# AdaLN transformer block with linear attention and a top-two expert layer

A Trainium2 kernel in raw Bass, and a series of changes to it. Each change is traced through the code, then its result is given.

The kernel computes the modulation rows from `c_t`, then takes 32 token tiles through normalisation, ReLU linear attention, projection and a second normalisation, one slot of a static loop per stage, and ends with a shared expert and eight routed experts with two chosen per token. Each engine and the SP queue runs its own program, and most matmul operands are held as fp16 high and low halves whose products are summed in PSUM. Tiles pass through small rings in SBUF, and `h2_d`, `h2t_d`, `mod_d`, `gab_d` and `gb_d` carry rows through DRAM. Routed tokens are listed into slots, gathered by `slot_token`, multiplied by the gate row that `slot_batch` selects, and added into `out` by an indirect DMA. Ordering between engines comes from explicit semaphores: compute steps add 1, DMAs add 16, and each consumer waits for a count.

## The inputs

The reference program's inputs, by name, type and shape:

~~~text
L0_attn_x: float32 [4, 1024, 512]
L0_attn_w_qkv: float32 [1536, 512]
L0_attn_w_proj: float32 [512, 512]
L0_attn_b_proj: float32 [512]
L0_ffn_gate_w: float32 [8, 512]
L0_ffn_router_bias: float32 [8]
L0_ffn_W1: float32 [8, 512, 352]
L0_ffn_W3: float32 [8, 512, 352]
L0_ffn_W2: float32 [8, 352, 512]
L0_ffn_sw1: float32 [704, 512]
L0_ffn_sw3: float32 [704, 512]
L0_ffn_sw2: float32 [512, 704]
L0_c: float32 [4, 512]
L0_wmod: float32 [512, 3072]
~~~

## The kernel

This version passes the check below. Parts that the changes do not touch are left out, as marked.

~~~python
from contextlib import ExitStack
import concourse.bass as bass
from concourse import mybir
F32 = mybir.dt.float32
F16 = mybir.dt.float16
I32 = mybir.dt.int32
U32 = mybir.dt.uint32
ALU = mybir.AluOpType
ACT = mybir.ActivationFunctionType
AX = mybir.AxisListType
P = 128
B, N, C = 4, 1024, 512
HEAD = 32
T = B * N
TILES = T // P
BT = N // P
KC = C // P
E, TOP = 8, 2
INTER = 352
SHARED = 704
SH_TILES = 6
SH_HALF = SHARED - 5 * P
SLOT_TILES = (T * TOP + E * (P - 1)) // P
SLOTS = SLOT_TILES * P
SCALE = 64.0
VK_SCALE = 1.0 / SCALE ** 3
GRP = 4
VKW = P + 4
IT = 3
LN_EPS, DEN_EPS, SUM_EPS = 1e-5, 1e-15, 1e-12
SA, CA = range(2)
GAB, SB, CB = range(3)
UP_COLS = KC * 2 * SHARED
SH_COLS = UP_COLS + SH_TILES * C
PIECE = SH_COLS // TILES
LAG = BT + 1
TAIL = LAG + 3
STEPS_PER_SLOT = 2
TAIL_STEPS = STEPS_PER_SLOT * TAIL
CHUNKS = TILES // 2
EARLY_STEPS = SH_TILES * CHUNKS
X_RING, QT_RING, HT_RING, XR_RING, X2_RING, H2T_RING, STAGE_RING, W_RING = 4, 10, 3, 2, 3, 3, 6, 4
G_RING, GB_RING, Y_RING = 4, 3, 3
WP = 2 * KC + 3
W13_COLS = KC * 2 * 2 * INTER
W_COLS = W13_COLS + IT * 2 * C
CONSTS = 5
SPLITS_FIRST = {-2: (4,), -1: (6,), 0: (10, 11)}
SPLITS_LAST = {-2: (5,), -1: (7, 8, 9)}
PAIR_RING = 4
TURNS_FROM = TAIL_STEPS + 11
LISTED = 3
PICKED = 4
BIG = 1e30
LIST_STEP = TURNS_FROM + TILES + 2
LAST_PIECES = 6
SHARED_PIECES = (E - 1) * WP
TAIL_PIECES = TAIL
VK_OPS = 6
MODS = 6
class Parts:
    pass
def at_least(eng, sem, count):
    if count > 0:
        eng.wait_ge(sem, count)
def ring_use(i, ring):
    return 16 * (i // ring + 1)
def ring_uses(total, j, ring):
    return 16 * len(range(j, total, ring))
def split_matmul(nc, out, lhs, rhs, first, last):
    (lh, ll), (rh, rl) = lhs, rhs
    nc.tensor.matmul(out, lh, rh, start=first, stop=False, skip_group_check=True)
    nc.tensor.matmul(out, lh, rl, start=False, stop=False, skip_group_check=True)
    return nc.tensor.matmul(out, ll, rh, start=False, stop=last, skip_group_check=True)
def rows_of(dram, i):
    return dram[i * P:(i + 1) * P, :]
def tile(i):
    return 0 <= i < TILES
# ... lines 79 to 86 left out
def spread(first, last, step, steps):
    return range(first + (last - first) * step // steps, first + (last - first) * (step + 1) // steps)
def w_turn(q):
# ... lines 90 to 93 left out
    return range(0)
def wp_turn(s):
    b, k = (s - 5) // BT, (s - 5) % BT
    if BT < s <= TILES and k < KC:
        return ((b, k),) if b else ()
    return ((0, 0),) if s == 7 else ((0, 1),) if s == 8 else ((0, 2), (0, 3)) if s == 9 else ()
def down_due(q):
    return q >= SH_TILES and q % SH_TILES == 0
def add_due(q):
    return q >= SH_TILES and q % SH_TILES == 1
def list_turn(q):
    return range(q - TURNS_FROM, q - TURNS_FROM + 1) if tile(q - TURNS_FROM) else range(0)
def step_width(j):
    return P if j < SH_TILES - 1 else SH_HALF
def sync_program(nc, m, sp):
    def load_x(i):
        if tile(i):
            at_least(sp, m.cen_done, i - X_RING + 1)
            sp.dma_start(m.xb[:, i % X_RING, :], rows_of(m.x, i)).then_inc(m.x_loaded[i % X_RING], 16)
    def load_sh(i):
        if tile(i):
            at_least(sp, m.s_lo, i - 1)
            sp.dma_start(m.sstage[:, i % 2, :], m.sh_flat[:, i * PIECE:(i + 1) * PIECE]).then_inc(m.s_loaded[i % 2], 16)
    def turn_h(i):
        if tile(i):
            sp.wait_ge(m.h_lo, i + 1)
            at_least(sp, m.q_done, i - HT_RING + 1)
            sp.dma_start_transpose(m.ht[:, i % HT_RING, :, :], m.hl[:, i % 2, :, :].rearrange("p s n -> p (s n)")).then_inc(m.ht_loaded[i % HT_RING], 16)
    def turn_o(t):
        if tile(t):
            sp.wait_ge(m.o_lo, t + 1)
            at_least(sp, m.y_done, t - 1)
            sp.dma_start_transpose(m.ot[:, t % 2, :, :], m.ol[:, t % 2, :, :].rearrange("p s n -> p (s n)")).then_inc(m.ot_loaded[t % 2], 16)
    def turn_h2(t):
        if tile(t):
# ... lines 129 to 133 left out
            sp.dma_start_transpose(m.h2t[:, t % H2T_RING, :, :], rows).then_inc(m.h2t_loaded[t % H2T_RING], 16)
            sp.dma_start(rows_of(m.h2_d, t), rows).then_inc(m.hl2_stored[t % 2], 16)
    def load_xr(t):
        if tile(t):
            at_least(sp, m.xg_done, t - XR_RING + 1)
            sp.dma_start(m.xr[:, t % XR_RING, :], rows_of(m.x, t)).then_inc(m.xr_loaded[t % XR_RING], 16)
    def store_x2(t):
        if tile(t):
            sp.wait_ge(m.x2_done, t + 1)
            sp.dma_start(rows_of(m.out, t), m.x2[:, t % X2_RING, :]).then_inc(m.x2_stored[t % X2_RING], 16)
    def store_h2t(t):
        if tile(t):
            sp.wait_ge(m.h2t_loaded[t % H2T_RING], ring_use(t, H2T_RING))
            sp.dma_start(m.h2t_d[t], m.h2t[:, t % H2T_RING, :, :].rearrange("p j n -> p (j n)")).then_inc(m.h2t_stored[t % H2T_RING], 16)
    def load_rows_f(b):
        at_least(sp, m.h_done, 8 * b - 8)
        for r, src in ((SA, m.mod_d[b, 0:C]), (CA, m.mod_d[b, C:2 * C])):
            sp.dma_start(m.rows_f[:, b % 2, r, :], src.partition_broadcast(P)).then_inc(m.rows_f_loaded[b % 2], 16)
    def load_rows_b(b):
        at_least(sp, m.h2_done, 8 * b - 8)
        at_least(sp, m.wp_mul, KC * b)
        sp.dma_start(m.rows_ga[:, :], m.mod_d[b, 2 * C:3 * C].partition_broadcast(P)).then_inc(m.rows_b_loaded[b % 2], 16)
        for r, src in ((GAB, m.gab_d[b, :]), (SB, m.mod_d[b, 3 * C:4 * C]), (CB, m.mod_d[b, 4 * C:5 * C])):
            sp.dma_start(m.rows_b[:, b % 2, r, :], src.partition_broadcast(P)).then_inc(m.rows_b_loaded[b % 2], 16)
    def load_wp(b, k):
        p = KC * b + k
        at_least(sp, m.wp_lo, p - 1)
        sp.dma_start(m.wp_raw[:, p % 2, :], m.wproj_t[k * P:(k + 1) * P, :]).then_inc(m.wp_loaded[p % 2], 16)
# ... lines 162 to 164 left out
        at_least(sp, m.up_done, SH_TILES * (n - 1))
        for u in range(2):
            t = 2 * n + u
            sp.wait_ge(m.h2t_stored[t % H2T_RING], ring_use(t, H2T_RING))
            sp.dma_start(m.s_ht[:, n % 2, u, :, :].rearrange("p j n -> p (j n)"), m.h2t_d[t]).then_inc(m.s_ht_loaded[n % 2], 16)
    def shared_step(q):
        n, j = q // SH_TILES, q % SH_TILES
        if j == 1:
            load_h(n + 1)
        if j == 2 and n == 1:
            sp.wait_ge(m.s_gb_loaded, 48)
            sp.dma_start(m.out[T:T + P, :], m.s_gb[:, 0, :]).then_inc(m.spare_stored, 16)
        if j == 4 and n in (BT // 2 + 1, BT + 1):
            b = n // (BT // 2) + 1
            sp.wait_ge(m.s_t1_done, BT * (b - 1))
            sp.wait_ge(m.spare_stored, 16)
            sp.dma_start(m.s_gb[:, b % 2, :], m.mod_d[b, 5 * C:6 * C].partition_broadcast(P)).then_inc(m.s_gb_loaded, 16)
    sp.dma_start(m.ct[:, :, :], m.c_t.rearrange("(k p) b -> p k b", p=P)).then_inc(m.c_loaded, 16)
    load_x(0)
    for k in range(KC):
        sp.dma_start(m.wmod[:, k, 0:2 * C], m.wmod_d[k * P:(k + 1) * P, 0:2 * C]).then_inc(m.wmod_loaded[k], 16)
    for n in range(KC):
        sp.dma_start(m.stage[:, n, :], m.pieces[n][0]).then_inc(m.stage_loaded[n], 16)
    load_x(1)
    load_x(2)
    for s in range(-3, TILES + TAIL):
        t = s - LAG
        if s >= -1:
            load_x(s + 4)
        load_sh(s)
        if 8 <= s <= 9:
            load_wp(0, s - 6)
        if s > 9:
            for b, k in wp_turn(s + 1):
                load_wp(b, k)
        if s == TILES - 1:
            sp.wait_ge(m.ht_loaded[(TILES - 1) % HT_RING], ring_use(TILES - 1, HT_RING))
            load_h(0)
        store_x2(t - 2)
        store_h2t(t - 3)
        if s == 1:
            sp.wait_ge(m.mod_copied, 2)
            sp.dma_start(m.mod_d[:, 0:2 * C], m.mod[:, 0:2 * C]).then_inc(m.mod_stored, 16)
            sp.wait_ge(m.mod_stored, 16)
        if s == 6:
            sp.wait_ge(m.mod_step, 12)
            sp.dma_start(m.mod_d[:, 2 * C:6 * C], m.mod[:, 2 * C:6 * C]).then_inc(m.mod_stored, 16)
            sp.dma_start(m.gab_d, m.gate_tmp[:, 0:C]).then_inc(m.mod_stored, 16)
            sp.dma_start(m.gb_d, m.mod[:, 5 * C:6 * C]).then_inc(m.mod_stored, 16)
            sp.wait_ge(m.mod_stored, 64)
            sp.wait_ge(m.stage_lo, len(m.pieces) + 1)
            load_rows_b(0)
            load_xr(0)
            for k in (0, 1):
                load_wp(0, k)
        turn_h(s + 2)
        if s < TILES and s % BT == 2 and s // BT + 1 < B:
            load_rows_f(s // BT + 1)
        if BT < s < TILES and s % BT == 4:
            load_rows_b(s // BT)
        if s >= LAG:
            load_xr(t + 1)
        turn_o(t)
        turn_h2(t - 2)
        if s == TILES:
            sp.wait_ge(m.cen_done, TILES)
            sp.wait_ge(m.h_done, TILES)
            for b in range(2):
                sp.dma_start(m.s_gb[:, b, :], m.mod_d[b, 5 * C:6 * C].partition_broadcast(P)).then_inc(m.s_gb_loaded, 16)
            sp.dma_start(m.bias[:, :], m.router_bias.partition_broadcast(P)).then_inc(m.s_gb_loaded, 16)
        if s >= TILES:
            for r in range(STEPS_PER_SLOT):
# ... lines 237 to 250 left out
def gpsimd_program(nc, m, pool):
    steps = 0
    def step(instruction):
        nonlocal steps
        steps += 1
        instruction.then_inc(m.consts, 1)
        pool.wait_ge(m.consts, steps)
    def deviation(i):
        if tile(i):
            pool.wait_ge(m.stat, 3 * i + 3)
            pool.tensor_tensor(m.rstd[:, i % 4, :], m.rstd[:, i % 4, :], m.minus_half[:, :], ALU.pow).then_inc(m.rstd_done, 1)
    def shift(i):
        if tile(i):
            pool.wait_ge(m.scaled, i + 1)
            at_least(pool, m.h_lo, i - 1)
            pool.tensor_tensor(m.h[:, i % 2, :], m.cen[:, i % 2, :], m.rows_f[:, (i // BT) % 2, SA, :], ALU.add).then_inc(m.h_done, 1)
    def deviation2(t):
        if tile(t):
            pool.wait_ge(m.stat2, 3 * t + 3)
            pool.tensor_tensor(m.rstd2[:, t % 2, :], m.rstd2[:, t % 2, :], m.minus_half[:, :], ALU.pow).then_inc(m.rstd2_done, 1)
    def shift2(t):
        if tile(t):
            pool.wait_ge(m.scaled2, t + 1)
            at_least(pool, m.h2_lo, t - 1)
            pool.tensor_tensor(m.h2[:, t % 2, :], m.cen2[:, t % 2, :], m.rows_b[:, (t // BT) % 2, SB, :], ALU.add).then_inc(m.h2_done, 1)
# ... lines 276 to 282 left out
    def o_low(t):
        if tile(t):
            pool.wait_ge(m.o_hi, t + 1)
            pool.tensor_tensor(m.ol[:, t % 2, 1, :], m.o_sb[:, t % 2, :], m.ol[:, t % 2, 0, :], ALU.subtract).then_inc(m.o_lo, 1)
# ... lines 287 to 292 left out
    def add_shared(n):
        for u in range(2):
            t = 2 * n + u
            pool.wait_ge(m.s_t1_done, t + 1)
            pool.wait_ge(m.x2_stored[t % X2_RING], ring_use(t, X2_RING))
            pool.indirect_dma_start(m.out, bass.IndirectOffsetOnAxis(ap=m.row_no[:, t:t + 1], axis=0), m.s_sum[:, u, :], None,
                                    compute_op=ALU.add).then_inc(m.shared_added[u], 16)
    step(pool.memset(m.minus_half[:, :], -0.5))
    step(pool.memset(m.v_sb[:, :, 0, :, P:P + 1], SCALE))
    step(pool.memset(m.v_sb[:, :, 1, :, P:P + 1], 0.0))
    for s in range(-3, TILES + TAIL):
# ... lines 304 to 321 left out
        add_bias(t)
        for b, k in wp_turn(s):
            wp_scale(b, k)
        o_low(t)
# ... lines 326 to 344 left out
    pool.tensor_copy(m.values[:, :, :, 0], m.token_no[:, :].unsqueeze(1).to_broadcast([P, TOP, TILES])).then_inc(m.r_consts, 1)
    pool.iota(m.spare_row[:, :], [[1, 1]], base=T, channel_multiplier=1, allow_small_or_imprecise_dtypes=True).then_inc(m.r_consts, 1)
    def gather(t):
        if t < SLOT_TILES:
            r = t % G_RING
            at_least(pool, m.xt_loaded[r], 16 * (t // G_RING))
            pool.indirect_dma_start(m.g[r][:, :], None, m.h2_d,
                                    bass.IndirectOffsetOnAxis(ap=m.slot_token[:, t:t + 1], axis=0)).then_inc(m.gathered[r], 16)
    def gather_gate(t):
        if t < SLOT_TILES:
            r = t % GB_RING
            at_least(pool, m.ey_ready, t - GB_RING + 1)
            pool.indirect_dma_start(m.gbr[r][:, :], None, m.gb_d,
                                    bass.IndirectOffsetOnAxis(ap=m.slot_batch[:, t:t + 1], axis=0)).then_inc(m.gbr_loaded[r], 16)
    def scatter(t):
        pool.wait_ge(m.ey_ready, t + 1)
        at_least(pool, m.scattered, 16 * t)
        pool.indirect_dma_start(m.out, bass.IndirectOffsetOnAxis(ap=m.slot_row[:, t:t + 1], axis=0), m.y[:, t % Y_RING, :], None,
                                compute_op=ALU.add).then_inc(m.scattered, 16)
    for q in range(TAIL_STEPS, EARLY_STEPS):
        if add_due(q):
            add_shared(q // SH_TILES - 1)
    pool.wait_ge(m.listed, 1)
    pool.wait_ge(m.w_lo, E * WP)
    gather(0)
    gather(1)
    pool.wait_ge(m.s_t1_done, 3 * BT)
    gather_gate(0)
    pool.wait_ge(m.at_lo, EARLY_STEPS)
    gather(2)
    gather(3)
    gather_gate(1)
    gather_gate(2)
    gather(4)
    add_shared(CHUNKS - 1)
    pool.wait_ge(m.spare_stored, 16)
    for j in range(2):
        pool.wait_ge(m.shared_added[j], 16 * CHUNKS)
    for t in range(SLOT_TILES):
        scatter(t)
# ... lines 385 to 387 left out
def vector_program(nc, m, v):
    def stats(i):
        if tile(i):
# ... lines 391 to 395 left out
            at_least(v, m.scaled, i - 3)
            v.tensor_scalar(m.rstd[:, i % 4, :], m.mv[:, i % 4, 1:2], LN_EPS, None, ALU.add).then_inc(m.stat, 1)
    def centre(i):
        if tile(i):
            if i % BT == 0 and i:
                v.wait_ge(m.rows_f_loaded[(i // BT) % 2], 32 * ((i // BT - 1) // 2 + 1) if (i // BT) % 2 else 32 * (i // BT // 2))
            v.wait_ge(m.stat, 3 * i + 2)
# ... lines 403 to 405 left out
    def h_low(i):
        if tile(i):
            v.wait_ge(m.h_hi, i + 1)
            v.tensor_tensor(m.hl[:, i % 2, 1, :], m.h[:, i % 2, :], m.hl[:, i % 2, 0, :], ALU.subtract).then_inc(m.h_lo, 1)
    def k_low(i):
        if tile(i):
            v.wait_ge(m.k_hi, i + 1)
            v.scalar_tensor_tensor(out=m.k_sb[:, i % 2, 1, :], in0=m.ps_k[:, :], scalar=0.0, in1=m.k_sb[:, i % 2, 0, :],
                                   op0=ALU.max, op1=ALU.subtract).then_inc(m.k_lo, 1)
    def v_low(i):
        if tile(i):
            v.wait_ge(m.v_hi, i + 1)
            v.tensor_tensor(m.v_sb[:, i % 2, 1, :, 0:P], m.ps_v[:, :].rearrange("p (g n) -> p g n", g=GRP),
                            m.v_sb[:, i % 2, 0, :, 0:P], ALU.subtract).then_inc(m.v_lo, 1)
    def q_low(i):
        if tile(i):
            v.wait_ge(m.q_hi, i + 1)
            v.scalar_tensor_tensor(out=m.qt[:, i % QT_RING, 1, :, :], in0=m.ps_q[:, :, :], scalar=0.0, in1=m.qt[:, i % QT_RING, 0, :, :],
                                   op0=ALU.max, op1=ALU.subtract).then_inc(m.q_lo, 1)
# ... lines 425 to 434 left out
    def vk_low(b):
        v.wait_ge(m.vk_part, VK_OPS * b + 5)
        v.tensor_tensor(m.vk[:, b % 2, 1, :, :], m.vk_tmp[:, :, :], m.vk[:, b % 2, 0, :, :], ALU.subtract).then_inc(m.vk_part, 1)
# ... lines 438 to 443 left out
    def divide(t):
        if tile(t):
            v.wait_ge(m.o_done, t + 1)
            v.tensor_scalar(m.den[:, :, :, :], m.ps_o[:, :, 0:2 * VKW].rearrange("p b (g n) -> p b g n", g=2)[:, :, :, P:VKW],
                            DEN_EPS, None, ALU.add).then_inc(m.div, 1)
            v.wait_ge(m.div, 4 * t + 1)
            v.reciprocal(m.den[:, :, :, :], m.den[:, :, :, :]).then_inc(m.div, 1)
# ... lines 451 to 465 left out
    def stats2(t):
        if tile(t):
# ... lines 468 to 472 left out
            at_least(v, m.scaled2, t - 1)
            v.tensor_scalar(m.rstd2[:, t % 2, :], m.mv2[:, t % 2, 1:2], LN_EPS, None, ALU.add).then_inc(m.stat2, 1)
    def centre2(t):
        if tile(t):
# ... lines 477 to 482 left out
    def h2_low(t):
        if tile(t):
            v.wait_ge(m.h2_hi, t + 1)
            v.tensor_tensor(m.hl2[:, t % 2, 1, :], m.h2[:, t % 2, :], m.hl2[:, t % 2, 0, :], ALU.subtract).then_inc(m.h2_lo, 1)
    def wp_low(b, k):
        p = KC * b + k
        v.wait_ge(m.wp_hi, p + 1)
        v.scalar_tensor_tensor(out=m.wproj[:, b % 2, k, 1, :], in0=m.wp_raw[:, p % 2, :], scalar=SCALE, in1=m.wproj[:, b % 2, k, 0, :],
                               op0=ALU.mult, op1=ALU.subtract).then_inc(m.wp_lo, 1)
    def split_low(n):
        dst = m.pieces[n][1]
        v.wait_ge(m.stage_hi, n + 1)
        v.scalar_tensor_tensor(out=dst[:, 1, :], in0=m.stage[:, n % STAGE_RING, :], scalar=SCALE, in1=dst[:, 0, :],
                               op0=ALU.mult, op1=ALU.subtract).then_inc(m.stage_lo, 1)
# ... lines 497 to 514 left out
    def add(n):
        for u in range(2):
            i, t = 2 * n + u, 2 * n + u
            v.wait_ge(m.sy_done, i + 1)
            if n == 0:
                v.wait_ge(m.s_gb_loaded, 48)
            if n in (BT, BT + BT // 2):
                v.wait_ge(m.s_gb_loaded, 64 if n == BT else 80)
            at_least(v, m.shared_added[u], 16 * n)
            v.scalar_tensor_tensor(out=m.s_sum[:, u, :], in0=m.ps_sy[u][:, 0:C], scalar=1.0 / SCALE, in1=m.s_gb[:, (t // BT) % 2, :],
                                   op0=ALU.mult, op1=ALU.mult).then_inc(m.s_t1_done, 1)
    def w_low(p):
        _, dst, rows, cols = w_piece(m, p)
        v.wait_ge(m.w_hi, p + 1)
        v.scalar_tensor_tensor(out=dst[:, 1, :], in0=m.w_stage[0:rows, p % W_RING, 0:cols], scalar=SCALE, in1=dst[:, 0, :],
                               op0=ALU.mult, op1=ALU.subtract).then_inc(m.w_lo, 1)
# ... lines 531 to 543 left out
    for s in range(-3, TILES + TAIL):
# ... lines 545 to 549 left out
        if s == -2:
            v.wait_ge(m.bc_done, 2)
            v.tensor_scalar(m.rows_f[:, 0, CA, :], m.ps_o[:, 1, :], 1.0, None, ALU.add).then_inc(m.row0_done, 1)
            v.wait_ge(m.row0_done, 2)
        q_low(s - 1)
# ... lines 555 to 581 left out
        if s == 0:
            v.wait_ge(m.mod_done, 2)
            v.tensor_scalar(m.mod[:, C:2 * C], m.ps_o[0:B, 0, :], 1.0, None, ALU.add).then_inc(m.mod_copied, 1)
        if s < TILES:
            divide(t)
# ... lines 587 to 616 left out
    def step(instruction):
        nonlocal steps
        steps += 1
        instruction.then_inc(m.r_step, 1)
        v.wait_ge(m.r_step, steps)
    def sum_logits():
        v.wait_ge(m.l_ready, TILES)
        v.tensor_tensor(m.logits[:, :, 0:E], m.logits[:, :, 0:E], m.logits[:, :, E:2 * E], ALU.add).then_inc(m.logits_ready, 1)
    def bias_scores():
        v.wait_ge(m.scores_ready, 1)
        v.wait_ge(m.r_consts, PICKED)
        step(v.tensor_tensor(m.sel[:, :, :], m.scores[:, :, :], m.bias[:, :].unsqueeze(1).to_broadcast([P, TILES, E]), ALU.add))
# ... lines 629 to 636 left out
    def pick_first():
        pick(0)
        step(v.scalar_tensor_tensor(out=m.sel[:, :, :], in0=m.choice[:, 0, :, :], scalar=-BIG, in1=m.sel[:, :, :],
                                    op0=ALU.mult, op1=ALU.add))
    def pick_second():
        pick(1)
        v.tensor_tensor(m.both[:, :, :], m.choice[:, 0, :, :], m.choice[:, 1, :, :], ALU.add).then_inc(m.both_ready, 1)
    def weigh():
# ... lines 645 to 647 left out
        step(v.tensor_tensor(m.wsum[:, :], m.weight[:, 0, :], m.weight[:, 1, :], ALU.add))
        step(v.tensor_scalar(m.wsum[:, :], m.wsum[:, :], SUM_EPS, None, ALU.max))
        step(v.reciprocal(m.wsum[:, :], m.wsum[:, :]))
        for k in range(TOP):
# ... lines 652 to 658 left out
    def add_runs():
# ... lines 660 to 662 left out
        step(v.tensor_tensor_scan(run[:, :, :].rearrange("p e t -> p (e t)"), m.carry[:, :, :].rearrange("p e t -> p (e t)"),
                                  m.totals[:, :, :].rearrange("p e t -> p (e t)"), 0.0, ALU.mult, ALU.add))
        step(v.tensor_scalar(m.padded[:, :], run[:, :, TILES - 1], float(P - 1), None, ALU.add))
        step(v.tensor_copy(m.count_i[:, :], m.padded[:, :]))
        step(v.tensor_scalar(m.count_i[:, :], m.count_i[:, :], -P, None, ALU.bitwise_and))
        step(v.tensor_copy(m.padded[:, :], m.count_i[:, :]))
        step(v.tensor_tensor_scan(m.ends[:, :], m.carry[:, 0, 1:1 + E], m.padded[:, :], 0.0, ALU.mult, ALU.add))
# ... lines 670 to 677 left out
    def name_slots():
        step(v.tensor_copy(m.slot[:, :, :], m.slotf[:, :, :]))
        step(v.tensor_scalar(m.part_i[:, 0, :, :], m.slot[:, :, :], P - 1, None, ALU.bitwise_and))
        step(v.tensor_scalar(m.part_i[:, 1, :, :], m.slot[:, :, :], P.bit_length() - 1, None, ALU.logical_shift_right))
        step(v.tensor_copy(m.lane[:, :, :], m.part_i[:, 0, :, :]))
        step(v.tensor_copy(m.tile_of[:, :, :], m.part_i[:, 1, :, :]))
# ... lines 684 to 687 left out
        v.tensor_tensor(m.lane_is[:, r, :, :], m.lane_no[:, :].unsqueeze(1).to_broadcast([P, TOP, P]),
                        m.lane[:, :, t].unsqueeze(2).to_broadcast([P, TOP, P]), ALU.is_equal).then_inc(m.pair_ready, 1)
        for k in range(TOP):
            v.scalar_tensor_tensor(out=m.tile_is[:, r, k, :, :], in0=m.tile_no[:, :, :], scalar=m.tile_of[:, k, t:t + 1],
                                   in1=m.values[:, k, t, :].unsqueeze(1).to_broadcast([P, SLOT_TILES, LISTED]),
                                   op0=ALU.is_equal, op1=ALU.mult).then_inc(m.pair_ready, 1)
    def list_tokens():
        v.wait_ge(m.pair_used, TOP * TILES)
        v.wait_ge(m.r_consts, 12)
        step(v.tensor_copy(m.listing[:, :, :], m.ps_list))
        step(v.tensor_scalar(m.tokenf[:, :], m.listing[:, :, 0], float(T // 2), None, ALU.add))
        step(v.tensor_copy(m.slot_token[:, :], m.tokenf[:, :]))
        step(v.tensor_scalar(m.slot_batch[:, :], m.slot_token[:, :], N.bit_length() - 1, None, ALU.logical_shift_right))
        step(v.tensor_tensor(m.weightf[:, :], m.listing[:, :, 1], m.listing[:, :, 2], ALU.add))
        step(v.tensor_scalar(m.slot_weight[:, :], m.weightf[:, :], 1.0 / SCALE ** 2, None, ALU.mult))
        step(v.tensor_scalar(m.weightf[:, :], m.weightf[:, :], 0.0, None, ALU.is_le))
        step(v.tensor_scalar(m.rowf[:, :], m.tokenf[:, :], -1.0, m.spare_row[:, 0:1], ALU.mult, ALU.add))
        step(v.tensor_tensor(m.rowf[:, :], m.rowf[:, :], m.weightf[:, :], ALU.mult))
        step(v.tensor_tensor(m.rowf[:, :], m.rowf[:, :], m.tokenf[:, :], ALU.add))
        v.tensor_copy(m.slot_row[:, :], m.rowf[:, :]).then_inc(m.listed, 1)
    def name_tiles():
        v.wait_ge(m.r_consts, 7)
        step(v.tensor_tensor(m.passed[:, :, :], m.ends[0:1, :].unsqueeze(1).to_broadcast([1, SLOT_TILES, E]),
                             m.tile_at[:, :].unsqueeze(2).to_broadcast([1, SLOT_TILES, E]), ALU.is_le))
        step(v.reduce_sum(m.eidf[:, :], m.passed[:, :, :], AX.X))
        step(v.tensor_scalar(m.eidf[:, :], m.eidf[:, :], float(E - 1), None, ALU.min))
        step(v.tensor_copy(m.eid[:, :], m.eidf[:, :]))
    beside = {TAIL_STEPS: (bias_scores,), TAIL_STEPS + 2: (pick_first,), TAIL_STEPS + 3: (pick_second,), TAIL_STEPS + 4: (weigh,),
# ... lines 716 to 736 left out
    def e_low(t):
        v.wait_ge(m.e_at_hi, t + 1)
        v.tensor_tensor(m.at[:, t % 2, 1, :, :], m.ps_a[:, :, :], m.at[:, t % 2, 0, :, :], ALU.subtract).then_inc(m.e_at_lo, 1)
    def e_out(t):
# ... lines 741 to 743 left out
        at_least(v, m.scattered, 16 * (t - Y_RING + 1))
        v.scalar_tensor_tensor(out=m.y[:, t % Y_RING, :], in0=m.ps_ey[:, 0:C], scalar=m.slot_weight[:, t:t + 1], in1=m.gbr[r][:, :],
                               op0=ALU.mult, op1=ALU.mult).then_inc(m.ey_ready, 1)
    e_multiply(0)
# ... lines 748 to 754 left out
def scalar_program(nc, m, act):
# ... lines 756 to 781 left out
    def sh_high(i):
        if tile(i):
            act.wait_ge(m.s_loaded[i % 2], ring_use(i, 2))
            act.activation(m.sh[:, 0, i * PIECE:(i + 1) * PIECE], m.sstage[:, i % 2, :], ACT.Copy, scale=SCALE).then_inc(m.s_hi, 1)
    def o_high(t):
        if tile(t):
            act.wait_ge(m.div, 4 * t + 4)
            if t >= 2:
                act.wait_ge(m.ot_loaded[t % 2], ring_use(t - 2, 2))
            act.activation(m.ol[:, t % 2, 0, :], m.o_sb[:, t % 2, :], ACT.Copy).then_inc(m.o_hi, 1)
# ... lines 792 to 803 left out
    def logits_out(t):
        if tile(t):
            act.wait_ge(m.l_done, t + 1)
            act.activation(m.logits[:, t, :], m.ps_l[:, :], ACT.Copy, scale=1.0 / SCALE).then_inc(m.l_ready, 1)
# ... lines 808 to 813 left out
    def vk_high(b):
        act.wait_ge(m.vk_part, VK_OPS * b + 4)
        at_least(act, m.o_done, BT * (b - 1))
        act.activation(m.vk[:, b % 2, 0, :, :], m.vk_tmp[:, :, :], ACT.Copy).then_inc(m.vk_part, 1)
    def load_stage(n):
        at_least(act, m.stage_lo, n - STAGE_RING + 1)
        act.dma_start(m.stage[:, n % STAGE_RING, :], m.pieces[n][0]).then_inc(m.stage_loaded[n % STAGE_RING], 16)
    def split_high(n):
        act.wait_ge(m.stage_loaded[n % STAGE_RING], ring_use(n, STAGE_RING))
        act.activation(m.pieces[n][1][:, 0, :], m.stage[:, n % STAGE_RING, :], ACT.Copy, scale=SCALE).then_inc(m.stage_hi, 1)
    def activate(q):
        n, j = q // SH_TILES, q % SH_TILES
# ... lines 826 to 841 left out
    def w_load(p):
        if p < E * WP:
            at_least(act, m.w_lo, p - W_RING + 1)
            src, _, rows, cols = w_piece(m, p)
            act.dma_start(m.w_stage[0:rows, p % W_RING, 0:cols], src).then_inc(m.w_loaded[p % W_RING], 16)
    w_next = W_RING - 1
    def w_loads(last):
# ... lines 849 to 852 left out
    def w_high(p):
        _, dst, rows, cols = w_piece(m, p)
        if p == 0:
            act.wait_ge(m.vk_done, TILES)
# ... lines 857 to 859 left out
        act.wait_ge(m.w_loaded[p % W_RING], ring_use(p, W_RING))
        staged = m.w_stage[0:rows, p % W_RING, 0:cols]
        act.activation(dst[:, 0, :], staged, ACT.Copy, scale=SCALE).then_inc(m.w_hi, 1)
    def convert_weights(q):
        for p in w_turn(q):
            w_loads(p + 1)
            w_high(p)
    act.wait_ge(m.c_loaded, 16)
    act.activation(m.sct[:, :, :], m.ct[:, :, :], ACT.Silu).then_inc(m.silu_done, 1)
    act.wait_ge(m.wmod_loaded[KC - 1], 16)
    for n in range(KC, STAGE_RING):
        load_stage(n)
    for n in range(KC):
        split_high(n)
    for s in range(-3, TILES + TAIL):
# ... lines 875 to 882 left out
        if s == -2:
            load_stage(STAGE_RING)
            load_stage(STAGE_RING + 1)
        for n in SPLITS_FIRST.get(s, ()):
            split_high(n)
# ... lines 888 to 894 left out
        for n in SPLITS_LAST.get(s, ()):
            split_high(n)
            if s == -1 and n < 9:
                load_stage(n + 3)
        if s == -2:
            load_stage(STAGE_RING + 2)
            load_stage(STAGE_RING + 3)
        v_high(s)
        if 0 < s <= TILES and s % BT == 0:
            vk_high(s // BT - 1)
        if s == 0:
            act.dma_start(m.bproj[:, :], m.b_proj.partition_broadcast(B)).then_inc(m.c_loaded, 16)
            act.dma_start(m.gstage[:, :, :], m.gate_t.rearrange("(k p) e -> p k e", p=P)).then_inc(m.c_loaded, 16)
            act.wait_ge(m.mod_done, 1)
            act.activation(m.mod[:, 0:C], m.ps_y[0:B, :], ACT.Copy).then_inc(m.mod_copied, 1)
        if 0 <= s <= 1:
            for k in range(KC):
                cols = slice((2 + 2 * s) * C, (4 + 2 * s) * C)
                act.dma_start(m.wmod[:, k, cols], m.wmod_d[k * P:(k + 1) * P, cols]).then_inc(m.wmod_loaded[KC * (s + 1) + k], 16)
        if s < TILES:
            o_high(t)
        sh_high(s)
        for j in m.mod_slots.get(s, ()):
            act.wait_ge(m.mod_done, j + 1)
            act.activation(m.mod[:, j * C:(j + 1) * C], m.ps_mod[j], ACT.Copy).then_inc(m.mod_copied, 1)
        for b, k in wp_turn(s):
            wp_high(b, k)
        if s == TILES:
            for p in range(W_RING - 1):
                w_load(p)
        if s >= TILES:
# ... lines 926 to 951 left out
    def e_silu(t):
        act.wait_ge(m.h1_done, t + 1)
        at_least(act, m.at_done, t - 1)
        act.activation(m.a[:, t % 2, 0:INTER], m.ps_h1[:, 0:INTER], ACT.Silu, scale=1.0 / SCALE).then_inc(m.e_silu, 1)
    def e_high(t):
        act.wait_ge(m.at_done, t + 1)
        at_least(act, m.ey_done, t - 1)
        act.activation(m.at[:, t % 2, 0, :, :], m.ps_a[:, :, :], ACT.Copy).then_inc(m.e_at_hi, 1)
# ... lines 960 to 964 left out
def tensor_program(nc, m, pe):
# ... lines 966 to 994 left out
    def sum_keys_values(i):
        if tile(i):
# ... lines 997 to 999 left out
            if i == 0:
                pe.wait_ge(m.consts, 3)
            if c == 0 and i:
                pe.wait_ge(m.vk_part, VK_OPS * (i // BT - 1) + 4)
            for g in range(GRP):
                cols = slice(g * P, (g + 1) * P)
                out = m.ps_vk[g // 2][:, g % 2, :]
                kh, kl = m.k_sb[:, i % 2, 0, cols], m.k_sb[:, i % 2, 1, cols]
                vh, vl = m.v_sb[:, i % 2, 0, g, :], m.v_sb[:, i % 2, 1, g, :]
                nc.tensor.matmul(out, kh, vh, start=c == 0 and g % 2 == 0, stop=False, skip_group_check=True)
                nc.tensor.matmul(out, kh, vl, start=False, stop=False, skip_group_check=True)
                mm = nc.tensor.matmul(out, kl, vh, start=False, stop=c == BT - 1, skip_group_check=True)
# ... lines 1012 to 1032 left out
            mm.then_inc(m.y_done, 1)
    def logits(t):
        if tile(t):
            pe.wait_ge(m.h2t_loaded[t % H2T_RING], ring_use(t, H2T_RING))
            pe.wait_ge(m.div, 4 * min(t + 4, TILES))
            at_least(pe, m.l_ready, t)
            for k in range(KC):
                nc.tensor.matmul(m.ps_l[:, :], m.h2t[:, t % H2T_RING, k, :], m.gate[:, k, :], start=k == 0, stop=False, skip_group_check=True)
                mm = nc.tensor.matmul(m.ps_l[:, 0:E], m.h2t[:, t % H2T_RING, KC + k, :], m.gate[:, k, 0:E], start=False, stop=k == KC - 1, skip_group_check=True)
            mm.then_inc(m.l_done, 1)
    def modulate(j):
        for k in range(KC):
            pe.wait_ge(m.wmod_loaded[KC * (j // 2) + k], 16)
            mm = nc.tensor.matmul(m.ps_mod[j], m.sct[:, k, :], m.wmod[:, k, j * C:(j + 1) * C], start=k == 0, stop=k == KC - 1)
        mm.then_inc(m.mod_done, 1)
    def up(q):
        n, j = q // SH_TILES, q % SH_TILES
        if j == 0:
            pe.wait_ge(m.s_ht_loaded[n % 2], 2 * ring_use(n, 2))
        at_least(pe, m.act_done, q - 2)
        if q == 2:
            pe.wait_ge(m.q_lo, TILES)
        for part in range(2 if j < SH_TILES - 1 else 1):
            for k in range(KC):
                lo = k * 2 * SHARED + (2 * j + part) * P
                mm = split_matmul(nc, m.ps_h[j % 3][:, part, :].rearrange("p (t n) -> p t n", t=2),
                                  (m.sh[:, 0, lo:lo + P], m.sh[:, 1, lo:lo + P]),
                                  (m.s_ht[:, n % 2, :, k, :], m.s_ht[:, n % 2, :, KC + k, :]), k == 0, k == KC - 1)
        mm.then_inc(m.up_done, 1)
# ... lines 1062 to 1080 left out
    for k in range(KC):
        pe.wait_ge(m.wmod_loaded[k], 16)
        for r in (0, 1):
            mm = nc.tensor.matmul(m.ps_o[:, r, :], m.sct_rep[:, k, :], m.wmod[:, k, r * C:(r + 1) * C], start=k == 0, stop=k == KC - 1)
            if k == KC - 1:
                mm.then_inc(m.bc_done, 1)
# ... lines 1087 to 1089 left out
    for s in range(TILES + TAIL):
# ... lines 1091 to 1096 left out
        attend(t)
        if s >= TILES and down_due(q):
            down(q // SH_TILES - 1)
        project_q(s)
# ... lines 1101 to 1117 left out
    for q in range(TAIL_STEPS, EARLY_STEPS):
# ... lines 1119 to 1127 left out
        for t in list_turn(q - 2):
            for k in range(TOP):
                pe.wait_ge(m.pair_ready, (1 + TOP) * t + 2 + k)
                nc.tensor.matmul(m.ps_list.rearrange("p t n -> p (t n)"), m.lane_is[:, t % PAIR_RING, k, :],
                                 m.tile_is[:, t % PAIR_RING, k, :, :].rearrange("p t n -> p (t n)"),
                                 start=t == 0 and k == 0, stop=t == TILES - 1 and k == TOP - 1, skip_group_check=True).then_inc(m.pair_used, 1)
    def expert_of(t):
        return pe.value_load(m.eid[0:1, t:t + 1], min_val=0, max_val=E - 1)
# ... lines 1136 to 1176 left out
def place_buffers(nc, m):
# ... lines 1178 to 1190 left out
    FIRST = (nc.sbuf_base + 31) // 32 * 32
    END = nc.sbuf_usable_end
    KEPT = FIRST + 5792
    SHARED_AT = KEPT + 2 * SH_COLS * 2
    W_STAGE_AT = SHARED_AT + 26624
    W_AT = W_STAGE_AT + W_RING * C * 4
    W_END = W_AT + E * W_COLS * 2
    BACK_AT = W_AT + 2 * W_COLS * 2 + 96
    NAMES_AT = W_AT + (E - 1) * W_COLS * 2
# ... lines 1200 to 1317 left out
    m.g = [(first, first, second, second)[j](f"g{j}", [P, 2 * C], F16) for j in range(G_RING)]
    m.xt = [(first, first, third, third)[j](f"xt{j}", [P, 2 * KC, P], F16) for j in range(G_RING)]
    m.gbr = [region(at, at + 2048)(f"gbr{j}", [P, C], F32) for j, at in enumerate((GATE_AT, ACT_AT, T1_AT))]
    m.y = region(AT_AT, AT_AT + 6144)("y", [P, Y_RING, C], F32)
    sb = region(W_END, END)
    m.a = sb("a", [P, 2, IT * P], F32)
    m.at = sb("at", [P, 2, 2, IT, P], F16)
def name_semaphores(m, sem):
    def ring(name, n):
        return [sem(f"{name}{j}") for j in range(n)]
    m.c_loaded, m.silu_done, m.rep_done, m.bc_done = sem("c_loaded"), sem("silu_done"), sem("rep_done"), sem("bc_done")
    m.row0_done = sem("row0_done")
    m.wmod_loaded, m.stage_loaded = ring("wmod_loaded", 3 * KC), ring("stage_loaded", STAGE_RING)
    m.stage_hi, m.stage_lo = sem("stage_hi"), sem("stage_lo")
    m.mod_done, m.mod_copied, m.mod_step, m.mod_stored = sem("mod_done"), sem("mod_copied"), sem("mod_step"), sem("mod_stored")
    m.consts = sem("consts")
    m.x_loaded, m.s_loaded, m.ht_loaded = ring("x_loaded", X_RING), ring("s_loaded", 2), ring("ht_loaded", HT_RING)
    m.rows_f_loaded, m.rows_b_loaded, m.wp_loaded = ring("rows_f_loaded", 2), ring("rows_b_loaded", 2), ring("wp_loaded", 2)
    m.stat, m.rstd_done, m.cen_done, m.scaled = sem("stat"), sem("rstd_done"), sem("cen_done"), sem("scaled")
    m.h_done, m.h_hi, m.h_lo = sem("h_done"), sem("h_hi"), sem("h_lo")
    m.k_done, m.k_hi, m.k_lo = sem("k_done"), sem("k_hi"), sem("k_lo")
    m.v_done, m.v_hi, m.v_lo = sem("v_done"), sem("v_hi"), sem("v_lo")
    m.q_done, m.q_hi, m.q_lo = sem("q_done"), sem("q_hi"), sem("q_lo")
    m.vk_done, m.vk_part, m.s_hi, m.s_lo = sem("vk_done"), sem("vk_part"), sem("s_hi"), sem("s_lo")
    m.xr_loaded, m.ot_loaded, m.h2t_loaded = ring("xr_loaded", XR_RING), ring("ot_loaded", 2), ring("h2t_loaded", H2T_RING)
    m.x2_stored, m.hl2_stored, m.h2t_stored = ring("x2_stored", X2_RING), ring("hl2_stored", 2), ring("h2t_stored", H2T_RING)
    m.xg_done, m.o_done, m.div, m.o_hi, m.o_lo = sem("xg_done"), sem("o_done"), sem("div"), sem("o_hi"), sem("o_lo")
    m.y_done, m.x2_done, m.stat2, m.rstd2_done = sem("y_done"), sem("x2_done"), sem("stat2"), sem("rstd2_done")
    m.cen2_done, m.scaled2, m.h2_done, m.h2_hi, m.h2_lo = sem("cen2_done"), sem("scaled2"), sem("h2_done"), sem("h2_hi"), sem("h2_lo")
    m.l_done, m.l_ready, m.wp_mul, m.wp_hi, m.wp_lo = sem("l_done"), sem("l_ready"), sem("wp_mul"), sem("wp_hi"), sem("wp_lo")
    m.s_ht_loaded, m.shared_added = ring("s_ht_loaded", 2), ring("shared_added", 2)
    m.s_gb_loaded, m.up_done, m.silu, m.h3c_done = sem("s_gb_loaded"), sem("up_done"), sem("silu"), sem("h3c_done")
    m.act_done, m.at_hi, m.at_lo, m.sy_done = sem("act_done"), sem("at_hi"), sem("at_lo"), sem("sy_done")
    m.s_t1_done = sem("s_t1_done")
    m.logits_ready, m.scores_ready, m.r_step, m.r_consts = sem("logits_ready"), sem("scores_ready"), sem("r_step"), sem("r_consts")
    m.both_ready, m.ranks_done = sem("both_ready"), sem("ranks_done")
    m.pair_ready, m.pair_used, m.listed = sem("pair_ready"), sem("pair_used"), sem("listed")
    m.w_loaded, m.w_hi, m.w_lo = ring("w_loaded", W_RING), sem("w_hi"), sem("w_lo")
    m.gathered, m.xt_loaded, m.gbr_loaded = ring("gathered", G_RING), ring("xt_loaded", G_RING), ring("gbr_loaded", GB_RING)
    m.scattered, m.spare_stored = sem("scattered"), sem("spare_stored")
    m.h1_done, m.h3_done, m.e_silu, m.e_act = sem("h1_done"), sem("h3_done"), sem("e_silu"), sem("e_act")
    m.a_padded, m.at_done, m.e_at_hi, m.e_at_lo = sem("a_padded"), sem("at_done"), sem("e_at_hi"), sem("e_at_lo")
    m.ey_done, m.ey_ready = sem("ey_done"), sem("ey_ready")
def adaln_block(nc, x, wqkv_t, wproj_t, b_proj, gate_t, router_bias, w1_d, w3_d, w2_d, sh_flat, c_t, wmod_d, out):
    m = Parts()
    m.x, m.wqkv_t, m.wproj_t, m.b_proj, m.gate_t, m.router_bias = x, wqkv_t, wproj_t, b_proj, gate_t, router_bias
    m.w1_d, m.w3_d, m.w2_d, m.sh_flat, m.c_t, m.wmod_d, m.out = w1_d, w3_d, w2_d, sh_flat, c_t, wmod_d, out
    def dram(name, shape, dt):
        return nc.dram_tensor(name, shape, dt).ap()
    m.h2_d, m.h2t_d = dram("h2_d", (T, 2 * C), F16), dram("h2t_d", (TILES, P, 2 * C), F16)
    m.mod_d, m.gab_d, m.gb_d = dram("mod_d", (B, 6 * C), F32), dram("gab_d", (B, C), F32), dram("gb_d", (B, C), F32)
    with ExitStack() as ctx:
        name_semaphores(m, lambda name: ctx.enter_context(nc.semaphore(name)))
        place_buffers(nc, m)
        def ps(name, shape):
            return ctx.enter_context(nc.psum_tensor(name, shape, F32))
        bank_k, bank_v, bank_q = ps("ps_kh", [P, C]), ps("ps_vh", [P, C]), ps("ps_qh", [P, C])
        bank_s = [ps(f"ps_vs{j}", [P, C]) for j in range(2)]
        bank_o, bank_y = ps("ps_o", [P, 2, C]), ps("ps_y", [P, C])
        m.ps_k, m.ps_v, m.ps_q = bank_k, bank_v, bank_q[:, :].rearrange("p (g n) -> p g n", g=GRP)
        m.ps_vk = [bank_s[j][:, 0:2 * (P + 1)].rearrange("p (g n) -> p g n", g=2) for j in range(2)]
        m.ps_o, m.ps_y = bank_o, bank_y
        m.ps_l = bank_o[:, 1, 2 * VKW:2 * VKW + 2 * E]
# ... lines 1381 to 1392 left out
            def _(sp):
                sync_program(nc, m, sp)
            @block.gpsimd
            def _(pool):
                gpsimd_program(nc, m, pool)
            @block.vector
            def _(v):
                vector_program(nc, m, v)
            @block.scalar
            def _(act):
                scalar_program(nc, m, act)
            @block.tensor
            def _(pe):
                tensor_program(nc, m, pe)
def kernel(L0_attn_x, L0_attn_w_qkv, L0_attn_w_proj, L0_attn_b_proj, L0_ffn_gate_w, L0_ffn_router_bias, L0_ffn_W1,
# ... lines 1408 to 1411 left out
    def t(a):
        return np.ascontiguousarray(np.asarray(a).T)
# ... lines 1414 to 1429 left out
    handles = {k: nc.dram_tensor(f"in_{k}", v.shape, mybir.dt.from_np(v.dtype), kind="ExternalInput").ap() for k, v in arrays.items()}
    out = nc.dram_tensor("out_0", (T + P, C), F32, kind="ExternalOutput").ap()
# ... lines 1432 to 1435 left out
~~~

## The check

Each version is built for the chip and then run in the instruction-level simulator with its race detector on. The run must end, and the outputs must be finite and agree with the reference within bounds. A version can fail by a data race (a PSUM bank conflict among them), a semaphore race, a deadlock, NaN or inf, wrong values, a read of memory that it has not written, or a refusal by the build. The simulator fills memory that was never written with NaN and refuses most reads of bytes that still belong to an earlier tile.

## Change 1, to the kernel above

~~~diff
--- before.py
+++ after.py
@@ -1042,7 +1042,7 @@
             mm.then_inc(m.l_done, 1)
     def modulate(j):
         for k in range(KC):
-            pe.wait_ge(m.wmod_loaded[KC * (j // 2) + k], 16)
+            pe.wait_ge(m.wmod_loaded[k], 16 * (j // 2 + 1))
             mm = nc.tensor.matmul(m.ps_mod[j], m.sct[:, k, :], m.wmod[:, k, j * C:(j + 1) * C], start=k == 0, stop=k == KC - 1)
         mm.then_inc(m.mod_done, 1)
     def up(q):
~~~

The change makes modulate wait for `wmod_loaded[k]` to reach `16 * (j // 2 + 1)`, where it waited for 16 on a separate semaphore for each column group. Two things are to be checked: whether the loads into `wmod` raise `wmod_loaded[k]` to every count that modulate waits for, and whether each such count shows that the columns `j * C` to `(j + 1) * C` have landed.

SP's opening loop loads `m.wmod[:, k, 0:2 * C]` with `.then_inc(m.wmod_loaded[k], 16)`, once for each of the KC = 4 values of k. ACT loads the remaining columns in slots 0 and 1 with `.then_inc(m.wmod_loaded[KC * (s + 1) + k], 16)`, which names entries 4 to 7 and then 8 to 11. Entries 0 to 3 therefore end at 16, while modulate asks them for 16 at j = 0 and 1, 32 at j = 2 and 3, and 48 at j = 4 and 5.

The count of 16 does show that columns 0 to 2C have landed. For j = 2 to 5 the landing is counted on entries that modulate does not read, so no count on entry k shows it.

Groups 2 to 5 are needed, because ACT copies `m.ps_mod[j]` behind `act.wait_ge(m.mod_done, j + 1)`. PE parks in modulate(2) at k = 0, with 16 against 32. `mod_done` stays at 2, so ACT parks on its wait for 3. The loads into entry 0 have all been spent, and the machine stops.

Verdict: it deadlocks.

Result: the version deadlocked.

~~~text
DeadlockException: Deadlock detected!
simulate(): machine quiescent with 25 timeline(s) still parked — deadlock:
  Core 0: PE is stuck at I-8663 (Matmult, kernel.py:1046): wmod_loaded0 (Sem105) is 16 and must be >= 32. Everything found on this core that adds to it has run; SP I-172 (DMACopy, kernel.py:185) is the last in program order.
  Core 0: PL is stuck at I-1257 (EventSemaphore, just before kernel.py:266): scaled (Sem148) is 6 and must be >= 7. ACT I-6094 (Activation, kernel.py:760) would add 1, but comes 4 instructions after I-6087, where ACT is stuck; 25 more ins
~~~

## Change 2, to the kernel above

~~~diff
--- before.py
+++ after.py
@@ -192,10 +192,8 @@
         if s >= -1:
             load_x(s + 4)
         load_sh(s)
-        if 8 <= s <= 9:
-            load_wp(0, s - 6)
-        if s > 9:
-            for b, k in wp_turn(s + 1):
+        for b, k in wp_turn(s + 1):
+            if s > 6:
                 load_wp(b, k)
         if s == TILES - 1:
             sp.wait_ge(m.ht_loaded[(TILES - 1) % HT_RING], ring_use(TILES - 1, HT_RING))
~~~

The change replaces the sync program's separate rule for `load_wp` in slots 8 and 9 with one rule that follows `wp_turn(s + 1)` in every slot after 6. Two things are to be checked: whether each pair `(b, k)` is loaded into `wp_raw` exactly once, and whether the `wp_lo` wait in `load_wp(0, 3)` can be met at the slot where it now stands.

`wp_turn` gives ((0, 0),) for 7, ((0, 1),) for 8 and ((0, 2), (0, 3)) for 9. With `if s > 6:` the new loop calls load_wp(0, 1) in slot 7, then load_wp(0, 2) and load_wp(0, 3) in slot 8. The block `if s == 6:` still runs `for k in (0, 1):`, so (0, 1) is loaded twice.

Both loads have p = 1 and write `m.wp_raw[:, 1, :]`. Their guard `at_least(sp, m.wp_lo, p - 1)` has count 0 and emits no wait. The Trainium skill, "DMA: Bandwidth & Descriptors", says that transfers on one queue start in order but their writes may finish in any order, so the two writes race. The bytes are equal, yet the repeat may also land over the rows of load_wp(0, 3), which waits for `wp_lo` alone, and it puts `wp_loaded[1]` 16 too high.

load_wp(0, 3) has p = 3 and waits for `wp_lo` 2, which wp_low(0, 0) and wp_low(0, 1) supply from rows requested in slot 6. That wait does not hang on its own load, and it stands after the collision of slot 7.

Verdict: it fails with a data race.

Result: the version failed with a data race.

~~~text
RaceCondition: Single-core race (core 0)
WRITE(wp_raw_86) without proper synchronization with prior op WRITE(wp_raw_86) that updates wp_loaded1 to 16, but this WRITE only waited on wp_loaded1 >= 0. Both are SDMA packets (numbered per (queue, engine) ring, over the whole run, in the order their producers registered them): prior is packets on HWDGE queue of SP (qSPDynamicHW) engines 0,1,2,3,4,5,6,7,8,9,10,11,12,13,14,15 (#47 on engine 0); current is packets on HWDGE queue of SP (qSPDynamicHW) engines 0,1,2,3,4,5,6,7,8,9,10,11,12,13,14,15 (#51 on engine 0): same ring (engine 0), but no packet from #47 up to (not including) #51 carries D [cut]
[cut]
~~~

## Change 3, to the kernel above

~~~diff
--- before.py
+++ after.py
@@ -210,8 +210,7 @@
             sp.wait_ge(m.mod_step, 12)
             sp.dma_start(m.mod_d[:, 2 * C:6 * C], m.mod[:, 2 * C:6 * C]).then_inc(m.mod_stored, 16)
             sp.dma_start(m.gab_d, m.gate_tmp[:, 0:C]).then_inc(m.mod_stored, 16)
-            sp.dma_start(m.gb_d, m.mod[:, 5 * C:6 * C]).then_inc(m.mod_stored, 16)
-            sp.wait_ge(m.mod_stored, 64)
+            sp.wait_ge(m.mod_stored, 48)
             sp.wait_ge(m.stage_lo, len(m.pieces) + 1)
             load_rows_b(0)
             load_xr(0)
~~~

The change removes the store of the last C columns of `mod` into `gb_d` and lowers the following wait on `mod_stored` from 64 to 48. Two things are to be checked: whether the count 48 covers every store that `load_rows_b(0)` depends on, and whether every row of `gb_d` that `gather_gate` reads has been written.

Slot 1 stores `m.mod_d[:, 0:2 * C]` and adds 16 to `mod_stored`. Slot 6 stores `m.mod_d[:, 2 * C:6 * C]` and `m.gab_d`, adding 32 more, so 48 is the full sum of three stores and no part of them can reach it alone. load_rows_b(0) reads `m.mod_d` from 2C to 5C and `m.gab_d[b, :]`, all of which those stores write. The lowered wait covers what follows it.

`gb_d` comes from `dram("gb_d", (B, C), F32)`, which only allocates four rows of 512 floats. The deleted `sp.dma_start(m.gb_d, m.mod[:, 5 * C:6 * C])` was what copied the gate into those rows. The copy of the same columns in `mod_d` is a different buffer, and it serves the refills of `s_gb`.

gather_gate still passes `m.gb_d` as the source of its indirect DMA, one row for each of the 128 partitions by `slot_batch`. Every row it fetches is memory that was never filled, which the simulator holds as NaN. e_out would then multiply by `m.gbr[r][:, :]`, and scatter would add the product into `out`.

Verdict: it produces NaN or inf.

Result: the version produced NaN or inf.

~~~text
NonfiniteError: gb_d has 65536 nan elements, 100% of the runs that the gather moves
~~~

## Change 4, to the kernel above

~~~diff
--- before.py
+++ after.py
@@ -174,10 +174,17 @@
         if j == 2 and n == 1:
             sp.wait_ge(m.s_gb_loaded, 48)
             sp.dma_start(m.out[T:T + P, :], m.s_gb[:, 0, :]).then_inc(m.spare_stored, 16)
+            for b in range(2):
+                sp.dma_start(rows_of(m.gb_rows_d, b), m.s_gb[:, b, :]).then_inc(m.gb_rows_stored, 16)
+        if j == 2 and n in (BT // 2 + 2, BT + 2):
+            b = n // (BT // 2) + 1
+            sp.wait_ge(m.s_gb_loaded, 16 * (b + 2))
+            sp.dma_start(rows_of(m.gb_rows_d, b), m.s_gb[:, b % 2, :]).then_inc(m.gb_rows_stored, 16)
         if j == 4 and n in (BT // 2 + 1, BT + 1):
             b = n // (BT // 2) + 1
             sp.wait_ge(m.s_t1_done, BT * (b - 1))
             sp.wait_ge(m.spare_stored, 16)
+            sp.wait_ge(m.gb_rows_stored, 16 * b)
             sp.dma_start(m.s_gb[:, b % 2, :], m.mod_d[b, 5 * C:6 * C].partition_broadcast(P)).then_inc(m.s_gb_loaded, 16)
     sp.dma_start(m.ct[:, :, :], m.c_t.rearrange("(k p) b -> p k b", p=P)).then_inc(m.c_loaded, 16)
     load_x(0)
@@ -210,8 +217,7 @@
             sp.wait_ge(m.mod_step, 12)
             sp.dma_start(m.mod_d[:, 2 * C:6 * C], m.mod[:, 2 * C:6 * C]).then_inc(m.mod_stored, 16)
             sp.dma_start(m.gab_d, m.gate_tmp[:, 0:C]).then_inc(m.mod_stored, 16)
-            sp.dma_start(m.gb_d, m.mod[:, 5 * C:6 * C]).then_inc(m.mod_stored, 16)
-            sp.wait_ge(m.mod_stored, 64)
+            sp.wait_ge(m.mod_stored, 48)
             sp.wait_ge(m.stage_lo, len(m.pieces) + 1)
             load_rows_b(0)
             load_xr(0)
@@ -354,7 +360,7 @@
         if t < SLOT_TILES:
             r = t % GB_RING
             at_least(pool, m.ey_ready, t - GB_RING + 1)
-            pool.indirect_dma_start(m.gbr[r][:, :], None, m.gb_d,
+            pool.indirect_dma_start(m.gbr[r][:, :], None, m.gb_rows_d,
                                     bass.IndirectOffsetOnAxis(ap=m.slot_batch[:, t:t + 1], axis=0)).then_inc(m.gbr_loaded[r], 16)
     def scatter(t):
         pool.wait_ge(m.ey_ready, t + 1)
@@ -369,6 +375,7 @@
     gather(0)
     gather(1)
     pool.wait_ge(m.s_t1_done, 3 * BT)
+    pool.wait_ge(m.gb_rows_stored, 16 * B)
     gather_gate(0)
     pool.wait_ge(m.at_lo, EARLY_STEPS)
     gather(2)
@@ -697,7 +704,7 @@
         step(v.tensor_copy(m.listing[:, :, :], m.ps_list))
         step(v.tensor_scalar(m.tokenf[:, :], m.listing[:, :, 0], float(T // 2), None, ALU.add))
         step(v.tensor_copy(m.slot_token[:, :], m.tokenf[:, :]))
-        step(v.tensor_scalar(m.slot_batch[:, :], m.slot_token[:, :], N.bit_length() - 1, None, ALU.logical_shift_right))
+        step(v.tensor_scalar(m.slot_batch[:, :], m.slot_token[:, :], (N // P).bit_length() - 1, None, ALU.logical_shift_right))
         step(v.tensor_tensor(m.weightf[:, :], m.listing[:, :, 1], m.listing[:, :, 2], ALU.add))
         step(v.tensor_scalar(m.slot_weight[:, :], m.weightf[:, :], 1.0 / SCALE ** 2, None, ALU.mult))
         step(v.tensor_scalar(m.weightf[:, :], m.weightf[:, :], 0.0, None, ALU.is_le))
@@ -1355,6 +1362,7 @@
     m.w_loaded, m.w_hi, m.w_lo = ring("w_loaded", W_RING), sem("w_hi"), sem("w_lo")
     m.gathered, m.xt_loaded, m.gbr_loaded = ring("gathered", G_RING), ring("xt_loaded", G_RING), ring("gbr_loaded", GB_RING)
     m.scattered, m.spare_stored = sem("scattered"), sem("spare_stored")
+    m.gb_rows_stored = sem("gb_rows_stored")
     m.h1_done, m.h3_done, m.e_silu, m.e_act = sem("h1_done"), sem("h3_done"), sem("e_silu"), sem("e_act")
     m.a_padded, m.at_done, m.e_at_hi, m.e_at_lo = sem("a_padded"), sem("at_done"), sem("e_at_hi"), sem("e_at_lo")
     m.ey_done, m.ey_ready = sem("ey_done"), sem("ey_ready")
@@ -1365,7 +1373,7 @@
     def dram(name, shape, dt):
         return nc.dram_tensor(name, shape, dt).ap()
     m.h2_d, m.h2t_d = dram("h2_d", (T, 2 * C), F16), dram("h2t_d", (TILES, P, 2 * C), F16)
-    m.mod_d, m.gab_d, m.gb_d = dram("mod_d", (B, 6 * C), F32), dram("gab_d", (B, C), F32), dram("gb_d", (B, C), F32)
+    m.mod_d, m.gab_d, m.gb_rows_d = dram("mod_d", (B, 6 * C), F32), dram("gab_d", (B, C), F32), dram("gb_rows_d", (B * P, C), F32)
     with ExitStack() as ctx:
         name_semaphores(m, lambda name: ctx.enter_context(nc.semaphore(name)))
         place_buffers(nc, m)
~~~

The change replaces `gb_d` with `gb_rows_d`, which holds P copies of each batch's gate row stored from `s_gb`, and derives `slot_batch` by a shorter shift. Two things are to be checked: whether each refill of `s_gb` comes after the store that reads its old contents, and whether `slot_batch` names a row of `gb_rows_d` that holds the gate of the token's batch.

In slot TILES the gates of batches 0 and 1 and the bias bring `s_gb_loaded` to 48. At n = 1 SP waits for 48 and stores both gates, so `gb_rows_stored` can reach 32. The n = 5 refill of slot 0 (b = 2) waits for `16 * b` = 32, with `s_t1_done` 8 and `spare_stored` 16 for its other readers. At n = 6 the store of b = 2 waits for 64, which includes that refill. The n = 9 refill of slot 1 (b = 3) waits for 48, all three stores, and n = 10 stores it after 80. Each such wait on the two counters equals the sum issued so far, so every refill follows the store of the old contents.

`(N // P).bit_length() - 1` is 3, so `slot_batch` is the token divided by 8, from 0 to 511. `rows_of(m.gb_rows_d, b)` spans rows 128b to 128b + 127, and token // 8 // 128 equals token // 1024, the batch. Pool waits for `16 * B` = 64, the sum of the four stores, before gather_gate(0). The 48 on `mod_stored` is the sum of the three stores left there, which load_rows_b(0) needs.

Verdict: it passes the check.

Result: the version passed the check.

## Change 5, on top of change 4

~~~diff
--- before.py
+++ after.py
@@ -704,7 +704,7 @@
         step(v.tensor_copy(m.listing[:, :, :], m.ps_list))
         step(v.tensor_scalar(m.tokenf[:, :], m.listing[:, :, 0], float(T // 2), None, ALU.add))
         step(v.tensor_copy(m.slot_token[:, :], m.tokenf[:, :]))
-        step(v.tensor_scalar(m.slot_batch[:, :], m.slot_token[:, :], (N // P).bit_length() - 1, None, ALU.logical_shift_right))
+        step(v.tensor_scalar(m.slot_batch[:, :], m.slot_token[:, :], N.bit_length() - 1, None, ALU.logical_shift_right))
         step(v.tensor_tensor(m.weightf[:, :], m.listing[:, :, 1], m.listing[:, :, 2], ALU.add))
         step(v.tensor_scalar(m.slot_weight[:, :], m.weightf[:, :], 1.0 / SCALE ** 2, None, ALU.mult))
         step(v.tensor_scalar(m.weightf[:, :], m.weightf[:, :], 0.0, None, ALU.is_le))
~~~

The change computes `slot_batch` by shifting `slot_token` right by `N.bit_length() - 1` instead of `(N // P).bit_length() - 1`. Two things are to be checked: whether every value of `slot_batch` lies within the `B * P` rows of `gb_rows_d`, and whether the row that `gather_gate` fetches holds the gate of the batch to which the slot's token belongs.

N is 1024, so `N.bit_length() - 1` is 10 and `slot_batch` becomes `slot_token` divided by 1024. Tokens run from 0 to 4095, which gives 0 to 3. `gb_rows_d` has `B * P` = 512 rows, so every index lies inside the buffer, and the wait for `gb_rows_stored` at 64 before gather_gate(0) means that each row has been written.

The stores go to `rows_of(m.gb_rows_d, b)`, which is rows 128b to 128b + 127. Rows 0 to 127 hold 128 copies of the gate of batch 0, and batch 1 begins at row 128, batch 2 at 256 and batch 3 at 384. The indices 0, 1, 2 and 3 therefore all fetch the gate of batch 0.

e_out computes `m.y` from `m.ps_ey[:, 0:C]` times `slot_weight` times `m.gbr[r][:, :]`, and scatter adds it to the token's row of `out`. For tokens 0 to 1023 the factor is right. For tokens 1024 to 4095 the routed experts' sum is multiplied by another batch's gate. The values are finite, but three batches of four are wrong.

Verdict: it gives wrong values.

Result: the version gave wrong values.

~~~text
output 0 (4, 1024, 512): relative error 1.184e+00 (under 2e-2 is asked for); farthest at (2, 171, 388): -29.7850341796875 for 30.857507705688477
~~~
